# A change to a kernel

A Trainium2 kernel in raw Bass. Each change is traced through the code before it is run; then its result is given, and at the end why.

## The kernel

This version passes the check below. Parts that the changes do not touch are left out, as marked.

~~~python
from contextlib import ExitStack
import itertools
import numpy as np
import concourse.bass as bass
from concourse import mybir
def build_program(nc, t, out):
    f32, i32 = mybir.dt.float32, mybir.dt.int32
    ALU, ACT, AX = mybir.AluOpType, mybir.ActivationFunctionType, mybir.AxisListType
    ds = bass.ds
    P = 128
    N, D = t["x"].shape
    E, ED = t["edge_attr_16"].shape
    LAYERS = t["L1_gnn_W1"].shape[0]
    HEADS, DK = t["L0_gnn_rel_att"].shape[:2]
    J = 4
    CHUNK = J * P
    CHUNKS = -(-E // CHUNK)
    EP = CHUNKS * CHUNK
    WINDOWS = -(-N // P)
# ... lines 20 to 22 left out
    STEPS = CHUNKS + WINDOWS - 1
    LAST = STEPS
    assert STEPS % 2 == 0 and CHUNKS % 4 == 0 and WINDOWS % 2 == 1
    RING = 7
    GROUP = 7
# ... lines 28 to 30 left out
    AGGW = D + HEADS + 1
# ... lines 32 to 34 left out
    CHUNK_, SLOT_, WIN_, GROUP_, END_ = (0, 255), (8, 7), (11, 63), (17, 7), (20, 1)
    UNROLL = 4
    BEFORE = 1
    ROWS = 2 * UNROLL
    assert LAST % UNROLL == 0 and GROUP >= UNROLL
    assert CHUNKS <= 255 and RING <= 7 and WINDOWS < 63 and WINDOWS // GROUP < 8
    assert LAST + ROWS <= 2 * P
    HALVES = ((0, 4), (4, 7))
# ... lines 43 to 49 stand in the diff
            return ctx.enter_context(nc.sbuf_tensor(name, shape, dt))
        def pb(name, shape, dt=f32):
            return ctx.enter_context(nc.psum_tensor(name, shape, dt))
        def sem(name):
            return ctx.enter_context(nc.semaphore(name))
        def dram(name, shape, dt=f32):
            return nc.dram_tensor(name, shape, dt).ap()
        src_d = dram("src_padded", (2, EP), i32)
        attr_d = dram("edge_attr_padded", (EP, ED))
        dst_d = dram("dst_padded", (EP,))
        steps_d = dram("step_table_rows", (2 * P,), i32)
        kv_d = dram("kv_rows", (NP, 2 * D))
        tab_d = dram("node_rows", (2, NP, D))
        v_d = dram("value_rows_by_edge", (CHUNKS, P, J * D))
        score_d = dram("scores_by_edge", (EP * HEADS,))
# ... lines 65 to 70 stand in the diff
        sums = sb("sums", [P, max(WINDOWS * AGGW, kv_words)])
        agg = sums[:, 0:WINDOWS * AGGW].rearrange("p (w k) -> p w k", k=AGGW)
        kv_rows = sums[:, 0:kv_words].rearrange("p (s j d) -> p s j d", s=RING, j=J)
        score = sb("score", [P, CHUNKS, FH])
        q_res = sb("q_res", [P, WINDOWS + 1, D])
# ... lines 76 to 78 left out
        ring = rows[:, 0:RING * CHUNK].rearrange("p (s j d) -> p s j d", s=RING, j=J)
        dst_rows = rows[:, 0:RING * CHUNK].rearrange("p (s e) -> p s e", s=RING)
        vals = rows[:, :].rearrange("p (s j k) -> p s j k", s=RING, j=J)
# ... lines 82 to 87 stand in the diff
        gate = sb("gate", [P, 2, J, D])
        group_y = gate[:, :, :, :].rearrange("p u j d -> p (u j) d")[:, 0:GROUP]
        GROUP_WORDS = GROUP * D
        nodes = sb("nodes", [P, 3 * GROUP_WORDS])
# ... lines 92 to 96 left out
        self_t = score_words[:, GROUP_WORDS:2 * GROUP_WORDS]
        node_u = nodes[:, 0:2 * D].rearrange("p (u d) -> p u d", d=D)
        node_t = nodes[:, GROUP_WORDS:GROUP_WORDS + 2 * D].rearrange("p (u d) -> p u d", d=D)
# ... lines 100 to 105 stand in the diff
        group_nmr = sb("group_nmr", [P, GROUP])
# ... lines 107 to 130 left out
        ident = sb("ident", [P, P])
# ... lines 132 to 141 left out
        cf = sb("cf", [P, 3, 2])
        wf = sb("wf", [P, 3, 2])
        div = sb("div", [P, WINDOWS])
        div_i = sb("div_i", [P, WINDOWS], i32)
# ... lines 146 to 151 stand in the diff
        mv = sb("mv", [P, WINDOWS, 2])
# ... lines 153 to 180 left out
        ends = sb("ends", [P, 4, HEADS])
# ... lines 182 to 185 left out
        ps_seg = [pb("ps_seg0", [P, 512]), pb("ps_seg1", [P, 512])]
        ps_big = [pb("ps_big0", [P, 512]), pb("ps_big1", [P, 512])]
        seg_banks = lambda k: ps_seg + ps_big if isinstance(k, int) and k == 1 else ps_seg
        ps_t = [pb("ps_t0", [P, 512]), pb("ps_t1", [P, 512])]
        ps_mm = [pb("ps_mm0", [P, 512]), pb("ps_mm1", [P, 512])]
        numbers = ps_mm[0][:, 0:P]
# ... lines 192 to 199 left out
        lasts_spread = sem("lasts_spread")
# ... lines 201 to 206 stand in the diff
        w_turned = sem("w_turned")
# ... lines 208 to 217 left out
        h0_ready = sem("h0_ready")
# ... lines 219 to 221 left out
        qkv_kept = sem("qkv_kept")
        h0_kept = sem("h0_kept")
# ... lines 224 to 247 left out
        rows_ready = sem("rows_ready")
        onehot_ready = sem("onehot_ready")
# ... lines 250 to 255 left out
        segsum_ready = sem("segsum_ready")
        agg_added = sem("agg_added")
# ... lines 258 to 260 left out
        agg_cleared = sem("agg_cleared")
        agg_zeroed = sem("agg_zeroed")
        gates_added = sem("gates_added")
        msg_ready = sem("msg_ready")
# ... lines 265 to 270 left out
        node_turned = sem("node_turned")
# ... lines 272 to 274 left out
        node_mm2_ready = sem("node_mm2_ready")
# ... lines 276 to 297 left out
        LIN_PASS = CONV_PASS + 2
# ... lines 299 to 304 stand in the diff
        def wait_alone(eng, name, semaphore, value):
            eng.wait_ge(semaphore, value).then_inc(waits_alone[name], 1)
        def one_before(value, count):
            return nc.s_assert_within(value - 1, 0, count - 2, skip_runtime_bounds_check_because="it is inside an If of value != 0")
        class Chain:
            def __init__(self, eng, semaphore, base=0):
                self.eng, self.sem, self.base, self.n = eng, semaphore, base, 0
            def __call__(self, ins, alone=False):
                ins.then_inc(self.sem, 1)
                self.n += 1
                if alone:
                    wait_alone(self.eng, "dve", self.sem, self.base + self.n)
                else:
                    self.eng.wait_ge(self.sem, self.base + self.n)
        load_no = itertools.count()
        class StepRow:
            def __init__(self, rows, at):
                self.rows, self.at = rows, at
            def get(self, field, most, step=0):
                shift, mask = field
                value = (self.rows[self.at + step] >> shift) & mask
                return nc.s_assert_within(value, 0, most, skip_runtime_bounds_check_because="the table holds no more")
            def ends(self, step):
                return (self.rows[self.at + step] >> END_[0]) != 0
        def each_step(eng, name, body, after=None, buffers=2, behind=None, turns=(0, LAST // UNROLL)):
            def load_rows(first):
                regs = [eng.alloc_register(f"{name}_row{i}_{next(load_no)}") for i in range(ROWS)]
                eng.load(regs, steps[0:1, ds(first, ROWS)])
                return [eng.snap(r, donate=True) for r in regs], regs
            def make_turn(i):
                rows_, regs = load_rows(i * UNROLL)
                for n in range(UNROLL):
                    body(i * UNROLL + (n + 1), (n + 1) % buffers, i * (UNROLL // 2) + (n + 1) // 2, StepRow(rows_, n + 1 + BEFORE))
                    if behind is not None and n + 1 in behind:
                        turn_ = StepRow(rows_, UNROLL + BEFORE)
                        with eng.If(turn_.ends(-1 - UNROLL)):
                            behind[n + 1](turn_.get(GROUP_, GROUPS - 1, -1 - UNROLL))
                if after is not None:
                    after(i * UNROLL + UNROLL, StepRow(rows_, UNROLL + BEFORE))
                for r in regs:
                    eng.free_register(r)
            begin, end = turns
            if begin == 0:
                rows_, regs = load_rows(0)
                body(0, 0, 0, StepRow(rows_, BEFORE))
                for r in regs:
                    eng.free_register(r)
            if end - begin == 1:
                make_turn(begin)
            else:
                with engine_loop(eng, begin, end) as i:
# ... lines 356 to 361 stand in the diff
            with engine_loop(eng, 1, WINDOWS // 2) as i:
                body(i * 2, 0, i)
                body(i * 2 + 1, 1, i)
# ... lines 365 to 381 left out
        def is_first(s):
            return isinstance(s, int) and s == 0
# ... lines 384 to 418 left out
        def _(sp):
# ... lines 420 to 460 left out
            sp.dma_start(dst_ch[:, :].rearrange("p (c j) -> p c j", j=J),
                         dst_d.rearrange("(c p j) -> p c j", p=P, j=J)).then_inc(dst_ch_loaded, 16)
            sp.wait_ge(table_made, 1)
# ... lines 464 to 469 stand in the diff
                wait_alone(sp, "sp", qkv_kept, w + 1)
# ... lines 471 to 485 left out
            def load_free(first, count):
                regs = [sp.alloc_register(f"free_at{i}_{next(load_no)}") for i in range(count)]
                sp.load(regs, free_at[0:1, ds(first, count)])
                return [sp.snap(r, donate=True) & 255 for r in regs], regs
            def chunk_pass(k, kind, read_sem, read_base, table=0, also=None):
# ... lines 491 to 522 left out
                wait_alone(sp, "sp", read_sem, read_base)
# ... lines 524 to 535 left out
                def make_turn(turn, half, more=True):
                    early = 0 if isinstance(turn, int) and turn == 1 else 1
                    freed, regs = load_free(turn * RING - (RING + early), RING + early)
                    for r in range(RING):
                        if kind == "scores":
                            wait_alone(sp, "sp", read_sem, freed[early + r])
                            sp.wait_ge(spilled[r], turn * 16).then_inc(slot_free, 1)
                        elif gathers:
                            sp.wait_ge(read_sem, freed[early + r] + read_base).then_inc(slot_free, 1)
                        else:
                            wait_alone(sp, "sp", read_sem, freed[early + r] + read_base)
                        fill(turn * RING + r, r)
                        if kind == "scores":
                            follow(turn, r)
                            if r == 1 and early:
                                wait_alone(sp, "sp", score_added, freed[0])
                                store_scores(turn - 2)
                    if gathers and more:
                        load_idx(turn + 1, 1 - half)
                    for reg in regs:
                        sp.free_register(reg)
# ... lines 557 to 570 left out
            sp.wait_ge(score_added, N_STEP)
# ... lines 572 to 576 left out
            sp.wait_ge(exp_ready, HEADS)
# ... lines 578 to 584 stand in the diff
                one = lambda a: a[ds(l, 1)]
# ... lines 586 to 593 left out
            sp.wait_ge(gates_added, LAYERS * N_STEP)
# ... lines 595 to 599 left out
        def _(pool):
# ... lines 601 to 641 left out
            def gather_pass(k, table, gated=False):
                first = isinstance(k, int) and k == 0
# ... lines 644 to 651 left out
                def body(c, n, pair):
                    half, r = divmod(n, RING)
                    turn = pair * 2 + half
                    if r == 0:
                        pool.wait_ge(idx_loaded[half], (pairs_before + pair + 1) * 16)
                    wait_alone(pool, "pool", slot_free, before * RING + c + 1)
                    for j in range(J):
                        pool.indirect_dma_start(
                            target[:, r, j, :], None, table,
                            bass.IndirectOffsetOnAxis(ap=idx[:, half, r, j:j + 1], axis=0)).then_inc(rows_landed[r], 16)
                        if first:
                            if j == 0 and not (isinstance(c, int) and c < 2):
                                tell_rows((r - 2) % RING, turn if r >= 2 else turn - 1)
                        elif j == J - 2 and not is_first(c):
                            tell_rows((r - 1) % RING, turn if r >= 1 else turn - 1)
# ... lines 667 to 669 left out
            def keep_h(w, u, turn):
                pool.wait_ge(h0_ready, w + 1)
# ... lines 672 to 677 stand in the diff
                wait_alone(pool, "pool", values_landed[r], (turn + 1) * 16)
                nc.gpsimd.tensor_copy(vals[:, r, :, D:D + HEADS],
                                      score[:, ds(c, 1), :].rearrange("p c (j h) -> p (c j) h", h=HEADS))
                nc.gpsimd.tensor_tensor(
# ... lines 682 to 685 left out
                    op=ALU.mult).then_inc(weighted, 1)
# ... lines 687 to 696 left out
        def _(pe):
# ... lines 698 to 772 left out
            def sum_segments(k, s, u, row, width, rhs, ready, ready_at):
                if not (isinstance(k, int) and k == 1):
                    pe.wait_ge(onehot_ready, onehot_no(k, s))
                for sem_, at in zip(ready, ready_at):
                    pe.wait_ge(sem_, at)
                banks = seg_banks(k)
                if len(banks) > 2 and not (isinstance(s, int) and s < len(banks)):
                    pe.wait_ge(agg_added, s - 3)
                for j in range(J):
                    last = nc.tensor.matmul(banks[u % len(banks)][:, 0:width], onehots[:, u, j, :], rhs(j), start=j == 0, stop=j == J - 1)
                last.then_inc(segsum_ready, 1)
# ... lines 784 to 808 left out
            def attend(s, u, turn, row):
                slot = row.get(SLOT_, RING - 1)
                if u % 2 == 0:
                    pe.wait_ge(even_ready, turn + 1)
                else:
                    pe.wait_ge(onehot_ready, N_ONEHOT + turn + 1)
                sum_segments(1, s, u, row, COLS, lambda j: vals[:, ds(slot, 1), j, :].rearrange("p s k -> p (s k)"),
                             (weighted,), (row.get(CHUNK_, CHUNKS - 1) + 1,))
            pe.wait_ge(ones_set, 1)
            for turns in ((0, 1), (1, LAST // UNROLL)):
# ... lines 819 to 824 stand in the diff
                def layer_turn(g):
                    turn_group(n, g, halves_u)
                def layer_hidden(g):
# ... lines 828 to 831 left out
                                         start=True, stop=True).then_inc(node_mm1_ready, 1)
# ... lines 833 to 854 stand in the diff
                k = CONV_PASS + i_conv
                n_conv = sum_no(k)
                def conv_turn(g):
                    turn_group(n_conv, g, halves_u if i_conv < 2 else halves_u + halves_self)
                def conv_sum(g):
                    if i_conv < 2:
                        sum_products(n_conv, g, halves_u, lambda i: [(of_window(group_t, i), w_conv[:, i_conv, :])],
                                     lambda h: wait_alone(pe, "pe", node_t_ready, g * 2 + (n_conv * GROUPS * 2 + h + 2)))
                    else:
# ... lines 864 to 874 stand in the diff
        def _(act):
            act.sem_inc(node_t_ready, 1)
# ... lines 877 to 963 left out
            def copy_group(n, g, copies):
                for m, (to, bank, (a, b)) in enumerate(copies):
                    act.wait_ge(node_turned, (n * GROUPS + g) * 2 + (g * (len(copies) - 2) + (m + 2)))
                    nc.scalar.copy(to[:, a * P:b * P], bank[:, 0:(b - a) * P]).then_inc(node_t_ready, 1)
# ... lines 968 to 983 left out
            def finish_and_store(g):
# ... lines 985 to 991 left out
                act.sem_inc(deviation_used, 1)
# ... lines 993 to 996 left out
            act.sem_inc(deviation_used, 1)
            mark_even(1, 0, 0, 0)
            nc.scalar.copy(agg[:, :, :], zero_col[:, :].rearrange("p (a b) -> p a b", a=1)
                           .to_broadcast([P, WINDOWS, AGGW])).then_inc(agg_zeroed, 1)
            each_step(act, "act", mark, buffers=4, behind={2: lambda g: copy_group(0, g, copies_u), 3: attend_group})
            finish_and_store(GROUPS - 2)
# ... lines 1003 to 1008 stand in the diff
                        act.wait_ge(node_mm1_ready, (l * GROUPS + g) * 2 + (h + 1))
                        nc.scalar.activation(group_h[:, a * P:b * P], ps_t[h][:, 0:(b - a) * P], ACT.Silu,
                                             bias=b1_col[:, 0:1]).then_inc(node_h_ready, 1)
                def layer_store(g):
# ... lines 1013 to 1024 stand in the diff
# ... lines 1025 to 1038 left out
        def _(dve):
# ... lines 1040 to 1130 left out
            slot_f, group_f, end_f = (table_f[:, n, :] for n in range(3))
            divide(cf[:, 0, :], RING, None, slot_f)
# ... lines 1133 to 1138 stand in the diff
            chain(V.scalar_tensor_tensor(tabi[:, :], end_f, float(1 << SLOT_[0]), cf[:, 0, :], ALU.mult, ALU.add))
            dve.sem_inc(table_made, 1)
# ... lines 1141 to 1152 left out
            V.tensor_copy(b_qkv[:, 1:3, :].rearrange("p a d -> p (a d)"), ps_big[1][:, 0:2 * D]).then_inc(w_ready, 1)
# ... lines 1154 to 1240 left out
            V.tensor_copy(ends[:, 2, :], b_e[:, 0, :]).then_inc(ends_ready, 1)
# ... lines 1242 to 1252 left out
            for h in range(HEADS):
                chain(V.scalar_tensor_tensor(b_e[:, :, h], from_left, carry[:, 0, h:h + 1], b_e[:, :, h], ALU.add, ALU.max))
                chain(V.scalar_tensor_tensor(b_e[:, :, h], from_right, carry[:, 1, h:h + 1], b_e[:, :, h], ALU.add, ALU.max))
# ... lines 1256 to 1261 stand in the diff
                                       numbers.rearrange("p (a n) -> p a n", a=1).to_broadcast([P, J, P]),
# ... lines 1263 to 1296 stand in the diff
            def summed(h, banks=ps_t):
                first, end = HALVES[h]
                return banks[h][:, 0:(end - first) * D].rearrange("p (w d) -> p w d", d=D)
            def win(a, w, width=D):
                return a[:, ds(w, 1), 0:width].rearrange("p w d -> p (w d)")
# ... lines 1302 to 1322 left out
            OPS_NORM = OPS_STATISTICS + 1
# ... lines 1324 to 1329 stand in the diff
                                grp(agg, g).rearrange("p w (h d) -> p w h d", d=DK),
                                rden[:, :, :].rearrange("p w (h a) -> p w h a", a=1).to_broadcast([P, GROUP, HEADS, DK]),
                                ALU.mult).then_inc(node_in_ready, 1)
            def add_attention(g):
                wait_alone(dve, "dve", node_mm2_ready, g * 2 + 2)
# ... lines 1335 to 1339 left out
                dve.sem_inc(node_finished, 1)
# ... lines 1341 to 1354 left out
            dve.wait_ge(segsum_ready, sum_no(1) * N_STEP)
            def mark_ahead(s, u, row, n):
                mark_edges(1, s + n, (u + n) % 4, row.get(CHUNK_, CHUNKS - 1, n), row.get(WIN_, WINDOWS, n))
            def attend(s, u, turn, row):
                if is_first(s):
                    mark_ahead(s, u, row, 1)
                if u % 2 == 1:
# ... lines 1362 to 1368 stand in the diff
                with dve.If(row.ends(-1)):
                    g = row.get(GROUP_, GROUPS - 1, -1)
                    wait_alone(dve, "dve", node_turned, g * 2 + 1)
                    wait_alone(dve, "dve", agg_added, s)
                    start_attention(g)
            wait_alone(dve, "dve", agg_zeroed, 1)
# ... lines 1375 to 1380 stand in the diff
                k = l + L1_PASS
                def start_layer(g):
                    do = Chain(dve, group_chain[1], (l * GROUPS + g) * OPS_LAYER)
                    V.tensor_tensor(group_u, grp(h_res, g), grp(agg, g), ALU.add).then_inc(node_in_ready, 1)
# ... lines 1385 to 1387 left out
                def finish_layer(g):
# ... lines 1389 to 1392 left out
                    dve.sem_inc(node_finished, 1)
# ... lines 1394 to 1403 left out
                    with dve.If(l == LAYERS - 1):
# ... lines 1405 to 1407 left out
                        own(V.scalar_tensor_tensor(grp(h_res, g), group_y[:, :, :], 0.0, across(dinv[:, ds(g * GROUP, GROUP)]),
# ... lines 1409 to 1423 stand in the diff
                def start_conv(g):
                    if i < 2:
                        V.tensor_tensor(group_u, grp(h_res, g), grp(agg, g), ALU.add).then_inc(node_in_ready, 1)
# ... lines 1427 to 1429 left out
                def finish_conv(g):
                    do = Chain(dve, group_chain[2 + i], g * OPS_CONV[i])
                    if i == 2:
                        V.tensor_tensor(of_half(x_res, g, 0), of_half(x_res, g, 0), summed(0), ALU.add)
                        V.tensor_tensor(of_half(x_res, g, 1), of_half(x_res, g, 1), summed(1), ALU.add).then_inc(node_finished, 1)
                        wait_alone(dve, "dve", node_finished, sum_no(k) * GROUPS + g + 2)
                        dve.sem_inc(group_done, 1)
                    else:
# ... lines 1438 to 1442 left out
                        dve.sem_inc(node_finished, 1)
                        do(V.tensor_tensor(grp(h_res, g), grp(h_res, g), down(b_conv[:, i, :]), ALU.add), alone=True)
                        if i == 0:
                            V.scalar_tensor_tensor(grp(h_res, g), grp(h_res, g), 0.0, across(dinv[:, ds(g * GROUP, GROUP)]),
                                                   ALU.max, ALU.mult).then_inc(group_done, 1)
                        else:
                            do(V.scalar_tensor_tensor(grp(x_res, g), grp(h_res, g), 0.0, grp(x_res, g), ALU.max, ALU.add),
                               alone=True)
# ... lines 1451 to 1465 stand in the diff
        'L2_gnn_b1', 'L2_gnn_W2', 'L2_gnn_b2', 'L3_gnn_W', 'L3_gnn_W_self']
# ... lines 1467 to 1480 left out
~~~

## The check

Each version is built for the chip and then run in the instruction-level simulator with its race detector on. The run must end, and the outputs must be finite and agree with the reference within bounds. A version can fail by a data race, a semaphore race, a deadlock, NaN or inf, wrong values, a read of memory that it has not written, or a refusal by the build. The simulator fills memory that was never written with NaN and refuses most reads of bytes that still belong to an earlier tile. The race detector takes semaphore waits and drains, with what follows from them, as order. Queue order serves between TensorE's matmuls and transposes, except in the row-tile case below; on another engine it does not order a compute instruction's write after an earlier compute instruction's read, whatever the distance. It also counts as data races, when nothing orders them, two engines on one PSUM bank and 32-partition quadrant, reads included; two matmuls from different row tiles of one tiling mode into one bank and quadrant; and two Pool instructions in which different Q7 cores both read or both write the same 16 partitions, the cores being counted from each operand's start partition. A wait on an engine's compute instruction covers its earlier compute instructions. Most reads of SBUF or PSUM bytes last written under another tensor's name are refused, padding included.

## Change 1, to the kernel above

~~~diff
--- before.py
+++ after.py
@@ -43,7 +43,7 @@
     assert HALVES[-1][1] == GROUP
     N_ONEHOT = LAST + 2
     N_STEP = LAST + 1
-    N_AGG = LAST
+    N_AGG = LAST + 1
     ctx = ExitStack()
     with ctx:
         def sb(name, shape, dt=f32):
@@ -65,6 +65,8 @@
         weight_d = dram("weights_by_edge", (EP * HEADS,))
         attr_sorted_d = dram("edge_attr_sorted", (EP, ED))
         gate_d = dram("gates_by_edge", (CHUNKS, P, J * D))
+        words_d = dram("step_words_by_field", (5, 2 * P), i32)
+        away_d = dram("distances_by_step", (2 * P, CHUNK))
         x_res = sb("x_res", [P, WINDOWS, D])
         h_res = sb("h_res", [P, WINDOWS, D])
         kv_words = RING * J * 2 * D
@@ -82,6 +84,18 @@
         gates = q_res[:, :, :].rearrange("p w d -> p (w d)")[:, 0:RING * J * D]\
             .rearrange("p (s j d) -> p s j d", s=RING, j=J)
         assert D == P
+        SUM_, SLOTS_, COUNT_, ENDS_, ENDED_ = range(5)
+        TURNS_ = LAST // UNROLL
+        SUM_WORDS, ROW_WORDS = 8, 12
+        q_flat = q_res[:, :, :].rearrange("p w d -> p (w d)")
+        away_at = RING * J * D
+        sum_words_at = away_at + (LAST + 2) * J
+        row_words_at = sum_words_at + TURNS_ * SUM_WORDS
+        assert row_words_at + TURNS_ * ROW_WORDS <= (WINDOWS + 1) * D
+        away = q_flat[:, away_at:sum_words_at]
+        sum_words = q_flat[0:1, sum_words_at:row_words_at].bitcast(i32).rearrange("a (i n) -> a i n", n=SUM_WORDS)
+        row_words = q_flat[0:1, row_words_at:row_words_at + TURNS_ * ROW_WORDS].bitcast(i32)\
+            .rearrange("a (i n) -> a i n", n=ROW_WORDS)
         onehots = sb("onehots", [P, 4, J, P])
         onehot, msg = onehots[:, 0:2], onehots[:, 2:4]
         onehot_t = onehot
@@ -100,6 +114,8 @@
         w_qkv = nodes[:, 2 * D:5 * D].rearrange("p (a d) -> p a d", d=D)
         b_qkv = nodes[:, GROUP_WORDS + 2 * D:GROUP_WORDS + 5 * D].rearrange("p (a d) -> p a d", d=D)
         dst_flat = nodes[:, 2 * GROUP_WORDS:2 * GROUP_WORDS + FLAT]
+        away_rows = nodes[:, 0:2 * CHUNK].rearrange("p (g e) -> p g e", g=2)
+        assert 2 * CHUNK <= 2 * GROUP_WORDS
         prod = msg[:, 0, :, 0:D]
         part = sb("part", [P, 2, FH])
         apart = sb("apart", [P, 2, J])
@@ -146,6 +162,9 @@
         table_f = sb("table_f", [P, 3, 2])
         pos_f = sb("pos_f", [P, 3, 2])
         tabi = sb("tabi", [P, 2], i32)
+        word = sb("word", [P, 5, 2], i32)
+        chunk_of = sb("chunk_of", [P, 2], i32)
+        base_of = sb("base_of", [P, 2])
         steps = sb("steps", [1, 2 * P], i32)
         ones_row = sb("ones_row", [P, P])
         stats = sb("stats", [P, WINDOWS, 6])
@@ -201,6 +220,13 @@
         table_made = sem("table_made")
         table_stored = sem("table_stored")
         steps_loaded = sem("steps_loaded")
+        words_made = sem("words_made")
+        words_stored = sem("words_stored")
+        words_loaded = sem("words_loaded")
+        away_fetched = sem("away_fetched")
+        away_made = sem("away_made")
+        away_stored = sem("away_stored")
+        away_loaded = sem("away_loaded")
         cleared = sem("cleared")
         params_loaded = sem("params_loaded")
         x_loaded = sem("x_loaded")
@@ -299,6 +325,7 @@
         GATE_TURNS = CHUNKS // UNROLL
         assert CHUNKS % UNROLL == 0 and UNROLL % 2 == 0 and GATE_TURNS < LAST // UNROLL
         sum_no = lambda k: k - 1
+        WORD_LOADS = 11
         N_ODD = LAST // 2 + 1
         onehot_no = lambda k, s: k * N_ONEHOT + s + (1 if isinstance(k, int) and k == 0 else N_ODD - N_ONEHOT + 1)
         GROUPS = WINDOWS // GROUP
@@ -356,6 +383,23 @@
                     make_turn(i)
         def engine_loop(eng, first, end):
             return eng.Fori(first, end)
+        def each_turn(eng, name, table, columns, body, turns=(0, LAST // UNROLL)):
+            def make_turn(i):
+                regs = [eng.alloc_register(f"{name}_word{n}_{next(load_no)}") for n in range(columns.stop - columns.start)]
+                eng.load(regs, table[0:1, ds(i, 1), columns].rearrange("a i n -> a (i n)"))
+                body(i, [eng.snap(r, donate=True) for r in regs])
+                for r in regs:
+                    eng.free_register(r)
+            begin, end = turns
+            if end - begin == 1:
+                make_turn(begin)
+            else:
+                with engine_loop(eng, begin, end) as i:
+                    make_turn(i)
+        def value_at(eng, word_):
+            return eng.value_load(word_.rearrange("a i n -> a (i n)"), min_val=0, max_val=1 << 20)
+        def up_to(value, most):
+            return nc.s_assert_within(value, 0, most, skip_runtime_bounds_check_because="the table holds no more")
         def each_window(eng, body):
             body(0, 0, 0)
             body(1, 1, 0)
@@ -464,6 +508,8 @@
             sp.dma_start(steps_d.rearrange("(g p) -> p g", p=P), tabi[:, :]).then_inc(table_stored, 16)
             sp.wait_ge(table_stored, 16)
             sp.dma_start(steps[0:1, :], steps_d.rearrange("(a s) -> a s", a=1)).then_inc(steps_loaded, 16)
+            sp.wait_ge(words_made, 1)
+            sp.dma_start(words_d.rearrange("f (g p) -> p f g", p=P), word[:, :, :]).then_inc(words_stored, 16)
             sp.dma_start(tab_d[1].rearrange("(p w) d -> p (w d)", p=P),
                          score[:, :, :].rearrange("p c k -> p (c k)")[:, 0:WINDOWS * D]).then_inc(table_cleared, 16)
             def store_kv(w, u, turn):
@@ -578,7 +624,31 @@
             sp.dma_start(flat(weight_d), scan_a).then_inc(weights_stored, 16)
             sp.wait_ge(weights_stored, 16)
             sp.dma_start(score[:, 0:RING, :], by_chunk(weight_d)[:, 0:RING, :]).then_inc(first_weights_loaded, 16)
+            def load_words():
+                sp.wait_ge(away_made, 2)
+                sp.dma_start(away_d.rearrange("(g p) e -> p g e", p=P), away_rows[:, :, :]).then_inc(away_stored, 16)
+                sp.wait_ge(words_stored, 16)
+                by_turn = lambda field, first, count: words_d[field:field + 1, first:first + LAST]\
+                    .rearrange("a (i n) -> a i n", n=UNROLL)[:, :, 0:count]
+                for to, source in (
+                    (sum_words[0:1, :, 0:4], by_turn(SUM_, BEFORE, 4)),
+                    (sum_words[0:1, :, 4:5], by_turn(ENDS_, 0, 1)),
+                    (sum_words[0:1, :, 5:6], by_turn(ENDED_, 0, 1)),
+                    (sum_words[0:1, :, 6:7], by_turn(ENDS_, UNROLL, 1)),
+                    (sum_words[0:1, :, 7:8], by_turn(ENDED_, UNROLL, 1)),
+                    (row_words[0:1, :, 0:4], by_turn(SLOTS_, BEFORE + 1, 4)),
+                    (row_words[0:1, :, 4:5], by_turn(SLOTS_, BEFORE + 1 + UNROLL, 1)),
+                    (row_words[0:1, :, 5:9], by_turn(COUNT_, BEFORE + 1, 4)),
+                    (row_words[0:1, :, 9:10], by_turn(COUNT_, BEFORE + 1 + UNROLL, 1)),
+                    (row_words[0:1, :, 10:11], by_turn(ENDS_, 0, 1)),
+                    (row_words[0:1, :, 11:12], by_turn(ENDED_, 0, 1)),
+                ):
+                    sp.dma_start(to, source).then_inc(words_loaded, 16)
+                sp.wait_ge(away_stored, 16)
+                sp.dma_start(away.rearrange("p (s j) -> p s j", j=J),
+                             away_d[BEFORE:BEFORE + LAST + 2, :].rearrange("s (p j) -> p s j", j=J)).then_inc(away_loaded, 16)
             def load_weights():
+                load_words()
                 sp.dma_start(score[:, RING:CHUNKS, :], by_chunk(weight_d)[:, RING:CHUNKS, :]).then_inc(weights_loaded, 16)
             chunk_pass(1, "values", segsum_ready, 0, also=load_weights)
             def layer_loads(l):
@@ -672,6 +742,11 @@
                 nc.gpsimd.tensor_copy(h_res[:, ds(w, 1), :], node_u[:, u:u + 1, :]).then_inc(h0_kept, 1)
             each_window(pool, keep_h)
             gather_pass(0, kv_d)
+            pool.wait_ge(words_made, 1)
+            pool.wait_ge(qkv_kept, WINDOWS)
+            for g in range(2):
+                pool.indirect_dma_start(away_rows[:, g, :], None, dst_d.rearrange("(c e) -> c e", e=CHUNK),
+                                        bass.IndirectOffsetOnAxis(ap=chunk_of[:, g:g + 1], axis=0)).then_inc(away_fetched, 16)
             pool.wait_ge(first_weights_loaded, 16)
             nc.gpsimd.memset(vals[:, :, :, D + HEADS:COLS], 1.0).then_inc(ones_set, 1)
             def weigh(c, r, turn):
@@ -819,6 +894,9 @@
                 each_step(pe, "pe", attend, buffers=4, behind={1: attend_turn, 2: attend_sum}, turns=turns)
             attend_turn(GROUPS - 1)
             attend_sum(GROUPS - 1)
+            pe.wait_ge(words_loaded, 16 * WORD_LOADS)
+            def chunk_words(tile_, slot, first, count):
+                return tile_.rearrange("p s j d -> p (s j d)")[:, ds(slot + first, count)]
             with pe.Fori(0, LAYERS) as l:
                 k = l + L1_PASS
                 n = l + 1
@@ -833,22 +911,48 @@
                 def layer_sum(g):
                     sum_products(n, g, halves_u, lambda i: [(of_window(group_h, i), w2[:, :])],
                                  lambda h: wait_alone(pe, "pe", node_h_ready, (l * GROUPS + g) * 2 + (h + 1)))
-                def add_gates(s, c, slot, u):
-                    pe.wait_ge(rows_ready, c + sum_no(k) * CHUNKS + 1)
-                    if is_first(s):
-                        wait_alone(pe, "pe", msg_ready, l * N_STEP)
+                add_base = pe.snap(l * N_STEP)
+                def add_gates(slot, u, marked):
+                    for source in (gates, ring):
+                        pe.lower_ap(chunk_words(source, slot, 0, CHUNK))
                     for n, source in enumerate((gates, ring)):
-                        last = nc.tensor.matmul(ps_big[u][:, :], ident[:, :],
-                                                source[:, ds(slot, 1), :, :].rearrange("p s j d -> p (s j d)"),
+                        if n == 1:
+                            pe.wait_ge(onehot_ready, marked)
+                        last = nc.tensor.matmul(ps_big[u][:, :], ident[:, :], chunk_words(source, slot, 0, CHUNK),
                                                 start=n == 0, stop=n == 1)
                     last.then_inc(gates_added, 1)
-                add_gates(0, 0, 0, 0)
-                def edge_layer(s, u, turn, row):
-                    if not (isinstance(s, int) and s == LAST):
-                        add_gates(s + 1, row.get(CHUNK_, CHUNKS - 1, 1), row.get(SLOT_, RING - 1, 1), 1 - u)
-                    sum_segments(k, s, u, row, D, lambda j: msg[:, u, j, 0:D], (msg_ready,), (l * N_STEP + s + 1,))
-                for turns in ((0, LAST // UNROLL - 1), (LAST // UNROLL - 1, LAST // UNROLL)):
-                    each_step(pe, "pe", edge_layer, behind={1: layer_turn, 2: layer_hidden, 3: layer_sum}, turns=turns)
+                def sum_messages(u, told):
+                    pe.wait_ge(msg_ready, told)
+                    for j in range(J):
+                        last = nc.tensor.matmul(ps_seg[u][:, 0:D], onehots[:, u, j, :], msg[:, u, j, 0:D],
+                                                start=j == 0, stop=j == J - 1)
+                    last.then_inc(segsum_ready, 1)
+                row_base = pe.snap(sum_no(k) * CHUNKS)
+                mark_base = pe.snap(onehot_no(k, 0))
+                pe.wait_ge(rows_ready, row_base + 1)
+                wait_alone(pe, "pe", msg_ready, add_base)
+                add_gates(0, 0, mark_base)
+                pe.wait_ge(rows_ready, row_base + up_to(value_at(pe, row_words[0:1, 0:1, 5:6]), CHUNKS))
+                add_gates(up_to(value_at(pe, row_words[0:1, 0:1, 0:1]), (RING - 1) * CHUNK), 1, mark_base)
+                sum_messages(0, add_base + 1)
+                def layer_steps(i, words, more):
+                    told = [pe.compute_val(i * UNROLL + add_base + (n + 1)) for n in range(1, UNROLL + 1)]
+                    marked = [pe.compute_val(i * UNROLL + mark_base + n) for n in range(1, UNROLL + 1)]
+                    landed = [pe.compute_val(row_base + up_to(words[5 + n], CHUNKS)) for n in range(1, UNROLL + 1)]
+                    for n in range(1, UNROLL + 1):
+                        u = n % 2
+                        if more or n < UNROLL:
+                            pe.wait_ge(rows_ready, landed[n - 1])
+                            add_gates(up_to(words[n], (RING - 1) * CHUNK), 1 - u, marked[n - 1])
+                        else:
+                            wait_alone(pe, "pe", onehot_ready, marked[n - 1])
+                        sum_messages(u, told[n - 1])
+                        part = {1: layer_turn, 2: layer_hidden, 3: layer_sum}.get(n)
+                        if part is not None:
+                            with pe.If(words[10] != 0):
+                                part(up_to(words[11], GROUPS - 1))
+                for begin, end, more in ((0, TURNS_ - 1, True), (TURNS_ - 1, TURNS_, False)):
+                    each_turn(pe, "pe", row_words, slice(0, 12), lambda i, words: layer_steps(i, words, more), (begin, end))
                 for part in (layer_turn, layer_hidden, layer_sum):
                     part(GROUPS - 1)
             for i_conv in range(3):
@@ -864,11 +968,28 @@
                         sum_products(n_conv, g, halves_u, lambda i: [(of_window(group_t, i), w_conv[:, 2, :]),
                                                                     (of_window(self_t, i), w_conv[:, 3, :])],
                                      lambda h: wait_alone(pe, "pe", node_t_ready, g * 4 + (n_conv * GROUPS * 2 + h + 4)))
-                def convolve(s, u, turn, row):
-                    slot = row.get(SLOT_, RING - 1)
-                    sum_segments(k, s, u, row, D, lambda j: ring[:, ds(slot, 1), j, :].rearrange("p s d -> p (s d)"),
-                                 (), ())
-                each_step(pe, "pe", convolve, behind={1: conv_turn, 2: conv_sum})
+                def sum_rows(slot, u, marked):
+                    pe.wait_ge(onehot_ready, marked)
+                    for j in range(J):
+                        last = nc.tensor.matmul(ps_seg[u][:, 0:D], onehots[:, u, j, :], chunk_words(ring, slot, j * D, D),
+                                                start=j == 0, stop=j == J - 1)
+                    last.then_inc(segsum_ready, 1)
+                pe.wait_ge(rows_ready, n_conv * CHUNKS + 1)
+                sum_rows(0, 0, onehot_no(k, 0))
+                def conv_steps(i, words):
+                    marked = [pe.compute_val(i * UNROLL + onehot_no(k, n)) for n in range(1, UNROLL + 1)]
+                    landed = [pe.compute_val(up_to(words[5 + n - 1], CHUNKS) + n_conv * CHUNKS) for n in range(1, UNROLL + 1)]
+                    for n in range(1, UNROLL + 1):
+                        slot = up_to(words[n - 1], (RING - 1) * CHUNK)
+                        pe.wait_ge(rows_ready, landed[n - 1])
+                        for j in range(J):
+                            pe.lower_ap(chunk_words(ring, slot, j * D, D))
+                        sum_rows(slot, n % 2, marked[n - 1])
+                        part = {1: conv_turn, 2: conv_sum}.get(n)
+                        if part is not None:
+                            with pe.If(words[10] != 0):
+                                part(up_to(words[11], GROUPS - 1))
+                each_turn(pe, "pe", row_words, slice(0, 12), conv_steps)
                 conv_turn(GROUPS - 1)
                 conv_sum(GROUPS - 1)
         @block.scalar
@@ -1003,6 +1124,7 @@
             copy_group(0, GROUPS - 1, copies_u)
             finish_and_store(GROUPS - 1)
             nc.scalar.activation(silu_of_zero[:, 1:2], zero_col[:, :], ACT.Silu)
+            act.wait_ge(words_loaded, 16 * WORD_LOADS)
             with act.Fori(0, LAYERS) as l:
                 def hidden(g):
                     for h, (a, b) in enumerate(HALVES):
@@ -1013,12 +1135,23 @@
                     hidden(g)
                     with act.If(g != 0):
                         store_group(l + 1, one_before(g, GROUPS), (l + 1) & 1)
-                def relu(s, u, turn, row):
-                    wait_alone(act, "act", segsum_ready, s + (l + 1) * N_STEP - (0 if is_first(s) else 1))
-                    act.wait_ge(gates_added, l * N_STEP + s + 1)
+                add_base = act.snap(l * N_STEP)
+                def relu(u, added):
+                    act.wait_ge(gates_added, added)
                     nc.scalar.activation(msg[:, u, :, 0:D], ps_big[u][:, :].rearrange("p (j d) -> p j d", d=D), ACT.Relu)\
                         .then_inc(msg_ready, 1)
-                each_step(act, "act", relu, behind={2: lambda g: copy_group(l + 1, g, copies_u), 3: layer_store})
+                def relu_steps(i, words):
+                    added = [act.compute_val(i * UNROLL + add_base + (n + 1)) for n in range(1, UNROLL + 1)]
+                    for n in range(1, UNROLL + 1):
+                        relu(n % 2, added[n - 1])
+                        if n == 2:
+                            with act.If(words[0] != 0):
+                                copy_group(l + 1, up_to(words[1], GROUPS - 1), copies_u)
+                        if n == 3:
+                            with act.If(words[0] != 0):
+                                layer_store(up_to(words[1], GROUPS - 1))
+                relu(0, add_base + 1)
+                each_turn(act, "act", row_words, slice(10, 12), relu_steps)
                 copy_group(l + 1, GROUPS - 1, copies_u)
                 hidden(GROUPS - 1)
                 store_group(l + 1, GROUPS - 2, (l + 1) & 1)
@@ -1133,6 +1266,14 @@
             for v, group in ((1, end_f), (2, group_f)):
                 divide(wf[:, v, :], GROUP, group, pos_f[:, v, :])
             chain(V.tensor_tensor(end_f, end_f, group_f, ALU.subtract))
+            V.tensor_scalar(word[:, SUM_, :], wf[:, 0, :], float(AGGW), None, ALU.mult)
+            V.tensor_scalar(word[:, SLOTS_, :], slot_f, float(CHUNK), None, ALU.mult)
+            V.tensor_scalar(word[:, COUNT_, :], cf[:, 0, :], 1.0, None, ALU.add)
+            V.tensor_copy(word[:, ENDS_, :], end_f)
+            V.tensor_copy(chunk_of[:, :], cf[:, 0, :])
+            V.tensor_scalar(base_of[:, :], wf[:, 0, :], float(P), None, ALU.mult)
+            V.tensor_copy(word[:, ENDED_, :], group_f).then_inc(words_made, 1)
+            dve.wait_ge(words_made, 1)
             chain(V.scalar_tensor_tensor(end_f, end_f, float(1 << END_[0] - GROUP_[0]), group_f, ALU.mult, ALU.add))
             chain(V.scalar_tensor_tensor(end_f, end_f, float(1 << GROUP_[0] - WIN_[0]), wf[:, 0, :], ALU.mult, ALU.add))
             chain(V.scalar_tensor_tensor(end_f, end_f, float(1 << WIN_[0] - SLOT_[0]), slot_f, ALU.mult, ALU.add))
@@ -1256,6 +1397,10 @@
                 V.tensor_tensor(a_e[:, :, h], score_e[:, :, h], b_e[:, :, h], ALU.subtract).then_inc(shifted, 1)
             dve.wait_ge(shifted, HEADS)
             add_skip(EARLY, GROUPS)
+            dve.wait_ge(away_fetched, 32)
+            for g in range(2):
+                V.tensor_scalar(away_rows[:, g, :], away_rows[:, g, :], base_of[:, g:g + 1], None, ALU.subtract)\
+                    .then_inc(away_made, 1)
             chain(V.tensor_copy(numbers, iota_f[:, :]))
             def mark_edges(k, s, u, c, w):
                 V.scalar_tensor_tensor(onehots[:, u, :, :],
@@ -1263,34 +1408,42 @@
                                        win_base[:, ds(w, 1)],
                                        dst_of(c).rearrange("p (j a) -> p j a", a=1).to_broadcast([P, J, P]),
                                        ALU.add, ALU.is_equal).then_inc(onehot_ready, 1)
-            def begin_pass(k):
-                dve.wait_ge(segsum_ready, sum_no(k) * N_STEP)
-                wait_alone(dve, "dve", agg_cleared, sum_no(k) * GROUPS)
-                if isinstance(k, int):
-                    dve.wait_ge(rows_ready, sum_no(k) * CHUNKS + 1)
-                mark_edges(k, 0, 0, 0, 0)
-            def mark_next(k, s, u, row):
-                if isinstance(k, int):
-                    dve.wait_ge(rows_ready, row.get(CHUNK_, CHUNKS - 1, 1) + (sum_no(k) * CHUNKS + 1))
-                mark_edges(k, s + 1, 1 - u, row.get(CHUNK_, CHUNKS - 1, 1), row.get(WIN_, WINDOWS, 1))
-            def add_previous(k, s, u, row, width):
-                dve.wait_ge(agg_added, s - 1 + sum_no(k) * N_AGG)
-                mine = win(agg, row.get(WIN_, WINDOWS - 1, -1), width)
-                V.tensor_tensor(mine, mine, seg_banks(k)[(u - 1) % len(seg_banks(k))][:, 0:width], ALU.add).then_inc(agg_added, 1)
-            def update_groups(k, start, finish, halves=2):
-                n = sum_no(k)
+            def mark_step(at, u):
+                V.scalar_tensor_tensor(onehots[:, u, :, :],
+                                       numbers.rearrange("p (a n) -> p a n", a=1).to_broadcast([P, J, P]), 0.0,
+                                       away[:, ds(at, J)].rearrange("p (j a) -> p j a", a=1).to_broadcast([P, J, P]),
+                                       ALU.add, ALU.is_equal).then_inc(onehot_ready, 1)
+            def sum_pass(k, start, finish, halves=2):
+                n_ = sum_no(k)
+                base = dve.snap(n_ * N_STEP)
+                wait_alone(dve, "dve", agg_cleared, n_ * GROUPS)
+                dve.wait_ge(segsum_ready, base)
+                mark_step(0, 0)
+                mark_step(J, 1)
                 def end_group(g):
-                    wait_alone(dve, "dve", node_mm2_ready, (n * GROUPS + g) * 2 + 2)
+                    wait_alone(dve, "dve", node_mm2_ready, (n_ * GROUPS + g) * 2 + 2)
                     finish(g)
-                def after(s, row):
-                    with dve.If(row.ends(-1 - UNROLL)):
-                        end_group(row.get(GROUP_, GROUPS - 1, -1 - UNROLL))
-                    with dve.If(row.ends(-1)):
-                        g = row.get(GROUP_, GROUPS - 1, -1)
-                        wait_alone(dve, "dve", node_turned, (n * GROUPS + g) * 2 + (g * (halves - 2) + 1))
-                        wait_alone(dve, "dve", agg_added, s + n * N_AGG)
+                def steps_of(i, words):
+                    upto = [dve.compute_val(i * UNROLL + base + n) for n in range(UNROLL + 1)]
+                    for n in range(1, UNROLL + 1):
+                        mine = sums[:, ds(up_to(words[n - 1], (WINDOWS - 1) * AGGW), D)]
+                        at = i * (UNROLL * J) + (n + 1) * J
+                        dve.wait_ge(agg_added, upto[n - 1])
+                        dve.lower_ap(mine)
+                        dve.lower_ap(away[:, ds(at, J)])
+                        dve.wait_ge(segsum_ready, upto[n])
+                        V.tensor_tensor(mine, mine, ps_seg[(n - 1) % 2][:, 0:D], ALU.add).then_inc(agg_added, 1)
+                        mark_step(at, (n + 1) % 2)
+                    with dve.If(words[4] != 0):
+                        end_group(up_to(words[5], GROUPS - 1))
+                    with dve.If(words[6] != 0):
+                        g = up_to(words[7], GROUPS - 1)
+                        wait_alone(dve, "dve", node_turned, (n_ * GROUPS + g) * 2 + (g * (halves - 2) + 1))
+                        wait_alone(dve, "dve", agg_added, upto[UNROLL])
                         start(g)
-                return after, lambda: end_group(GROUPS - 1)
+                each_turn(dve, "dve", sum_words, slice(0, 8), steps_of)
+                end_group(GROUPS - 1)
+                dve.sem_inc(agg_added, 1)
             def of_half(a, g, h):
                 first, end = HALVES[h]
                 return a[:, ds(g * GROUP + first, end - first), :]
@@ -1324,6 +1477,7 @@
             OPS_ATT = 1 + OPS_STATISTICS
             def start_attention(g):
                 do = Chain(dve, att_chain, g * 2)
+                wait_alone(dve, "dve", away_stored, 16)
                 do(V.tensor_scalar(rden[:, :, :], agg[:, ds(g * GROUP, GROUP), D:D + HEADS], 1e-30, None, ALU.max), alone=True)
                 do(V.reciprocal(rden[:, :, :], rden[:, :, :]), alone=True)
                 V.tensor_tensor(group_u.rearrange("p w (h d) -> p w h d", d=DK),
@@ -1362,7 +1516,9 @@
                     mark_ahead(s, u, row, 2)
                 if not is_first(s):
                     dve.wait_ge(segsum_ready, s)
-                    add_previous(1, s, u, row, AGGW)
+                    dve.wait_ge(agg_added, s - 1)
+                    mine = win(agg, row.get(WIN_, WINDOWS - 1, -1), AGGW)
+                    V.tensor_tensor(mine, mine, seg_banks(1)[(u - 1) % len(seg_banks(1))][:, 0:AGGW], ALU.add).then_inc(agg_added, 1)
             def after_attend(s, row):
                 with dve.If(row.ends(-1 - UNROLL)):
                     finish_attention(row.get(GROUP_, GROUPS - 1, -1 - UNROLL))
@@ -1375,6 +1531,9 @@
             each_step(dve, "dve", attend, after_attend, buffers=4, behind={3: add_attention})
             add_attention(GROUPS - 1)
             finish_attention(GROUPS - 1)
+            dve.sem_inc(agg_added, 1)
+            dve.wait_ge(words_loaded, 16 * WORD_LOADS)
+            dve.wait_ge(away_loaded, 16)
             inverse_root(chain, dinv[:, :], agg[:, :, D + HEADS], 1.0, root_all[:, 0, :], root_all[:, 1, :])
             OPS_LAYER, OPS_RESIDUAL = OPS_STATISTICS + 4, 1 + OPS_NORM + 1
             with dve.Fori(0, LAYERS) as l:
@@ -1409,15 +1568,7 @@
                                                    ALU.max, ALU.mult), alone=True)
                         assert own.n == OPS_RESIDUAL
                     dve.sem_inc(group_done, 1)
-                begin_pass(k)
-                def edge_layer(s, u, turn, row):
-                    dve.wait_ge(segsum_ready, sum_no(k) * N_STEP + s)
-                    if not is_first(s):
-                        add_previous(k, s, u, row, D)
-                    mark_next(k, s, u, row)
-                after, end_last = update_groups(k, start_layer, finish_layer)
-                each_step(dve, "dve", edge_layer, after)
-                end_last()
+                sum_pass(k, start_layer, finish_layer)
             OPS_CONV = (2, 3 + OPS_NORM, 0)
             for i in range(3):
                 k = CONV_PASS + i
@@ -1451,15 +1602,7 @@
                             normalise(do, x_res, g)
                             V.tensor_scalar(grp(h_res, g), group_y[:, :, :], 0.0, None, ALU.max).then_inc(group_done, 1)
                     assert do.n == OPS_CONV[i]
-                begin_pass(k)
-                def convolve(s, u, turn, row):
-                    dve.wait_ge(segsum_ready, sum_no(k) * N_STEP + s)
-                    if not is_first(s):
-                        add_previous(k, s, u, row, D)
-                    mark_next(k, s, u, row)
-                after, end_last = update_groups(k, start_conv, finish_conv, 2 if i < 2 else 4)
-                each_step(dve, "dve", convolve, after)
-                end_last()
+                sum_pass(k, start_conv, finish_conv, 2 if i < 2 else 4)
 _INS = ['x', 'src', 'dst', 'edge_attr_16', 'L0_gnn_Wk', 'L0_gnn_bk', 'L0_gnn_Wq', 'L0_gnn_bq', 'L0_gnn_Wv', 'L0_gnn_bv',
         'L0_gnn_Wa', 'L0_gnn_ba', 'L0_gnn_rel_att', 'L0_gnn_rel_msg', 'L0_gnn_rel_pri', 'L0_gnn_skip', 'L1_gnn_We',
         'L1_gnn_be', 'L1_gnn_W1', 'L1_gnn_b1', 'L1_gnn_W2', 'L1_gnn_b2', 'L1_gnn_gamma', 'L1_gnn_beta', 'L2_gnn_W1',
~~~

### Trace

1. Hunks in order.
- `N_AGG` becomes LAST+1.
- DRAM `words_d` (5,256) i32 and `away_d` (256,512).
- Views `away`, `sum_words`, `row_words` in `q_res` behind `gates`; `away_rows` = `nodes[:, 0:1024]`.
- SBUF `word`, `chunk_of`, `base_of`; seven semaphores; `WORD_LOADS` = 11; helpers `each_turn`, `value_at`, `up_to`.
- SP stores `word`; `load_words` stores `away_rows`, loads the word columns in 11 DMAs, and `away`.
- Pool gathers `dst_d` rows into `away_rows`.
- PE layer and conv passes read `row_words` and wait on `rows_ready` themselves.
- ACT `relu` loses its `segsum_ready` wait.
- DVE makes the words, subtracts `base_of`, gains `mark_step` and `sum_pass`, a wait on `away_stored`, and one `sem_inc(agg_added, 1)` per pass.

2. Space in `q_res`. `gates` ends at 7·4·128 = 3584. N and E are not printed. An example that meets the asserts is WINDOWS 49, CHUNKS 196, LAST 244, 61 turns: 3584+984+488+732 = 5788 ≤ 6400.

3. Making the words. The seven new DVE ops read `wf`, `cf`, `slot_f`, `group_f`, `end_f` after `chain(V.tensor_tensor(end_f, ...))`, whose wait covers earlier DVE writes. Is `end_f` overwritten under the copy? `dve.wait_ge(words_made, 1)` stands before the next write. SP and Pool both wait `words_made`; `base_of` is read later on DVE, behind that same wait. All operands are SBUF.

4. Word indices against the old rows; step s is table row s+1.
- DVE step s = 4i+n adds step s−1, row 4i+n. `by_turn(SUM_, BEFORE, 4)` column n−1 is row 1+4i+n−1, which agrees.
- `ends(-1 - UNROLL)` was row 4i, `ends(-1)` row 4i+4: columns 4,5 and 6,7.
- `row_words` column m (0 to 4) is row 4i+2+m, step 4i+1+m. The layer uses `words[n]` for step s+1, conv uses `words[n - 1]` for step s. Turn 0 column 0 is step 1, as the prologue needs.
- The largest slice ends at 6+LAST ≤ 254, by `LAST + ROWS <= 2 * P`.
All 8 and all 12 columns are written under the name `q_res`: 5+6 = 11 DMAs, and PE, ACT, DVE each wait for the full 176.

5. Values of `away`. `dst_ch` is laid out `(c p j)`; the load reads `s (p j)`, so edge p·4+j of the step's chunk lands at partition p. The old test was number + `win_base[w]` = dst; the new is number = dst − 128·w. The lines that fill `win_base` and bound `cf` for the unused table rows are left out. `at` reaches (LAST+1)·4, the last 4 words of `away`. `mark_step` has one PSUM tensor input, `numbers`, which the Trainium skill, "PSUM — Partial Sum Buffer", allows as the maximum for VectorE. The load has 8·246 runs per engine, far under 65,535.

6. Do the loads into `q_res` overtake its pass-0 readers? SP has passed `sp.wait_ge(score_added, N_STEP)` and `exp_ready` before `load_words`. The words lie above 3584, so later `gates` fills miss them.

7. `away_rows` over `nodes[0:1024]`. That covers `node_u` (0:256), `w_qkv` (256:640) and the first half of `node_t` (896:1024). `pool.wait_ge(qkv_kept, WINDOWS)` follows the products that read `w_qkv` and `node_t`. `keep_h` also reads `node_u`, on Pool, and signals `h0_kept`; queue order does not put the gather's write after that read. No printed Pool line waits on `h0_kept`. `gather_pass(0, kv_d)` waits `slot_free`, which follows `read_sem` and `spilled` on SP, so an earlier DVE wait on `h0_kept` would carry through. The waiters on `h0_kept` and the body of `add_skip` are left out. This stays open, neither shown nor closed.

8. After the gather: DVE waits `away_fetched` 32, both DMAs in full; SP waits `away_made` 2, then stores. The next writer of these bytes, `group_u` in `start_attention`, stands behind `wait_alone(dve, "dve", away_stored, 16)`; ACT's `copy_group` follows through `node_turned`. A cycle? DVE's subtract needs only Pool past pass 0, and it comes before the attention steps. The place of `also` in `chunk_pass` is left out; it already had to deliver weights from chunk 7 on.

9. `agg_added`. Attention gives LAST increments plus one `sem_inc`: 245 = N_STEP = `base` for n_ = 1. Step 1 waits 245, met; step 2 waits 246, the first add; step 244 waits 488 and brings 489; `upto[UNROLL]` = 489; the `sem_inc` makes 490 = 2·245. Can the sequencer's increment pass the last add? The last group starts behind `wait_alone(dve, "dve", agg_added, upto[UNROLL])`, and `end_group(GROUPS - 1)` waits for its result before the `sem_inc`. Attention has the same wait at s in `after_attend`.

10. One-hots and `ps_seg`. Marks per pass: 2+LAST = `N_ONEHOT`, so `onehot_no` holds. At DVE step s, `mark_step` writes buffer (s+1)%2, last read by PE sum s−1, and `dve.wait_ge(segsum_ready, upto[n])` = base+s covers that sum; the add before it consumes the wait and the mark is issued behind it. PE sum s writes `ps_seg[s%2]`, read by the DVE add of step s−2. Mark s comes after that add on DVE, and PE waits `marked` = mark_base+s inside `add_gates`, or alone at s = LAST. Conv waits it in `sum_rows`. The opening marks wait `segsum_ready` ≥ base.

11. The removed ACT wait. `relu` s writes `msg[s%2]`, read by sum s−2. PE order is add(0), add(1), sum(0), add(2), sum(1), add(3). So add(s) follows sum(s−2), and `gates_added` ≥ add_base+s+1 is an increment on that later matmul, which covers the earlier ones; the Trainium skill, "TensorE: Matmul & The Clock Gate", has matmuls finishing in program order. In layer 0, `msg` is `onehots[:, 2:4]`, whose attention reads are earlier matmuls and whose DVE marks precede mark_base. Increments per layer: 2+(LAST−1) = N_STEP.

12. `ps_big`. add(s+1) writes the bank that `relu` s−1 read; `sum_messages` s−1 waited `msg_ready` ≥ add_base+s. add(0) waits `msg_ready` ≥ add_base, covering both banks of the previous layer. The `gates`/`ring` pair keeps `start` on the first matmul only.

13. The removed DVE waits on `rows_ready` served PE's read of `ring` in conv. PE now waits n_conv·CHUNKS+chunk+1 through `COUNT_`, and +1 at step 0. The slot word is slot·512 ≤ 3072, and 3072+512 = 3584 fits the ring.

14. Build. PE holds 12 loaded words plus 12 computed values per turn, against 8 rows before. The Trainium skill does not say how many registers a sequencer has or how many one load may fill; this is an unmeasured risk, not a finding.

15. Weighing. Counts, indices and bank order close on printed lines, and no fault is certain. The possible ones, by first meeting: a refusal over registers (step 14), then a race on `node_u` (step 7), then a gather index out of range in unused rows (step 5). Each rests on unprinted lines. The riskiest new access is the gather into `away_rows`, closed for the product readers by `pool.wait_ge(qkv_kept, WINDOWS)` and for later writers by the wait on `away_stored`. The forecast is a pass, with moderate confidence.

Verdict before the run: it passes the check (chance of passing: 60 in 100).

### Result

The version failed with a data race.

~~~text
RaceCondition: Single-core race (core 0)
WRITE(nodes) without proper synchronization with prior op READ(nodes) which is Pool instruction #73, but this WRITE is only synchronized with Pool instructions through #71. The current op is SDMA packets on SWDGE queue 0 (qPoolDynamic) engines 0,1,2,3,4,5,6,7,8,9,10,11,12,13,14,15 (#784 on engine 0).
Prior Instruction I-2317 :  PL TensorCopy wait:S[h0_ready]>=49 out=[dt.float32@h_res_set+6144:[[6272, 128], [1, 128]]] in=[dt.float32@nodes_set:[[2688, 128], [1, 128]]]  update:S[h0_kept]++1
Current Instruction I-2969 :  PL DMACopy out=[dt.float32@nodes_set:[[2688, 128], [1, 512]]] in=[dt.float32@dst_padded_set:[[512, 196], [1, 512]], dt.int32@chunk_of_set:[[2, 128], [1, 1]], R[Pool_last_index_2967]] queue=qPoolDynamic mode=Copy oob_is_err=True cce_op=AluOpType.bypass single_packet=False ant_dge_precooked=False  update:S[away_fetched]+=16
~~~

## Trying a fix

Step 7 found this and left it open: Pool #73 is `keep_h` reading window 48 from `node_u`, unordered before the gather, DMA #784, writes `away_rows` over `nodes`. Waiting until `h0_kept` reaches `WINDOWS`, 49, also covers window 47's copy in the other buffer.

~~~diff
--- before.py
+++ after.py
@@ -744,4 +744,5 @@
             gather_pass(0, kv_d)
             pool.wait_ge(words_made, 1)
+            pool.wait_ge(h0_kept, WINDOWS)
             pool.wait_ge(qkv_kept, WINDOWS)
             for g in range(2):
~~~

Each window's `keep_h` copy adds one to `h0_kept`, so 49 means that every read of `node_u` by `keep_h` has ended before Pool issues either gather. The copies precede the wait on Pool itself, so it adds no cycle. The bytes of `w_qkv` and `node_t` stay behind `qkv_kept`. A later fault may have been hidden: gather indices in unused rows, register counts, or the new waits in the layer and conv passes. Chance of passing: 70 in 100.

The patched version ran through, but was refused by a rule of the check.

~~~text
loaded_wait: it waits on a semaphore against a value that is loaded from memory and that nothing bounds; a chip waits for ever on a negative one: load it with value_load(min_val=, max_val=), which asserts them, or wait against max(value, 0): ['Activation_tmp_8544', 'Activation_tmp_8548', 'Activation_tmp_8564', 'Activation_tmp_8568', 'Activation_tmp_8582', 'DVE_tmp_10160', 'DVE_tmp_10187', 'DVE_tmp_10238', 'DVE_tmp_10248', 'DVE_tmp_10252',
~~~

### A second try, on top of the first

The race on `nodes` is gone: the run ended, and a rule that it had hidden now refuses the waits. `each_turn` loads words with `eng.load` and snaps them unmasked, and `up_to` only asserts a range with its runtime check skipped. The group word thus reaches `node_turned`, `node_h_ready` and `node_mm2_ready` unbounded, in `copy_group`, `layer_store` and `end_group`; that likely gives the Activation and DVE names. The list is cut. The same slip stands on PE: `landed` for `rows_ready`, and its group parts. The replaced code masked, as `StepRow.get` and `load_free` still do. A mask of 255 in `up_to` serves every such word, since `CHUNKS <= 255` and groups are fewer; slot and sum offsets exceed 255 and serve no wait, so they stay unmasked.

~~~diff
--- before.py
+++ after.py
@@ -400,4 +400,6 @@
             return eng.value_load(word_.rearrange("a i n -> a (i n)"), min_val=0, max_val=1 << 20)
         def up_to(value, most):
+            if most <= 255:
+                value = value & 255
             return nc.s_assert_within(value, 0, most, skip_runtime_bounds_check_because="the table holds no more")
         def each_window(eng, body):
~~~

Chunk counts and group numbers are at most 255, so the mask leaves every value in use unchanged and makes each wait's loaded part non-negative, in the form that `load_free` already uses. Offsets into `ring` and `sums` keep their full width. The run had ended before this rule spoke, which favours a pass. What remains is an extra register for the masked value, or a bound lost through `compute_val`. Chance of passing: 82 in 100.

The patched version passed the check.

The pass confirms both tries together. The mask cures the second fault: each loaded count or group number in a wait is now between 0 and 255. It changes no count or group number in use: it keeps a bad word from making a wait negative, but does not make that word right. The first try rests in part on left-out lines: `h0_kept` counts only the copies of `keep_h`, not any other reader of `node_u`. No run tested the sites singly, nor a chip the patched version. One correction: the second cause names `node_h_ready`, but `layer_store` calls `hidden`, which waits on `node_mm1_ready`; `node_h_ready` is waited on by PE.

## Why change 1 failed

The check's rule decides the first fault: outside TensorE, queue order does not place a write after an earlier compute instruction's read, whatever the distance, so the length of `gather_pass(0, kv_d)` counts for nothing. In the passing kernel `keep_h` had no such DMA behind it; the lines that order later writers of `nodes` are left out.

The second rule: a value loaded from memory needs a bound before a wait uses it, for a chip waits for ever on a negative one.

The Trainium skill, "GPSIMD Engine Reference", says a Q7 core starts the next Pool instruction without waiting for the others. Whether a core could lag by a whole gather pass is not settled, and was not run.

The trace in hindsight. Step 7 named the pair and said "No printed Pool line waits on `h0_kept`", then left it "neither shown nor closed", because an earlier DVE wait "would carry through". Step 15 turned that hope into a pass, with "Each rests on unprinted lines". That is backwards: the race stood on printed lines, and only its closing needed an unseen one.

Steps 4 and 13 checked which word is used where and how large a slot word is, but no step asked what bounds a loaded word that a wait uses. The removed `row.get` calls masked, by `& mask` in the printed kernel; `up_to` in the diff did not.

Step 15 also listed a register refusal, first in order of meeting; the build accepted the kernel. The out-of-range gather index did not show in the patched version, which keeps the same gather and the same `chunk_of`. The counts of steps 2 and 9 recount correctly.

To carry over. When a change points a new writer, such as a DMA, at SBUF bytes that already have other views, list every earlier access of those bytes, including compute instructions on the issuing queue. For each, find what orders the new write after it, such as a wait on that access, for a compute instruction's access a wait on a later compute instruction of its engine or an explicit drain of that engine, or a chain of waits that leads from one of these. An access with no such order in sight is a likely race until the order is found. When a change replaces the decoding of loaded words, check that each word used in a wait is still bounded, by an operation such as a mask or `max(value, 0)` or by `value_load(min_val=, max_val=)`, and not only by an assertion whose runtime check is skipped.
